# A change to a kernel

A Trainium2 kernel in raw Bass. Each change is traced through the code before it is run; then its result is given, and at the end why.

## The inputs

From the reference program:

~~~python
kernel_name = 'mk_adj_resnorm_d4_adj_128_a2f505'
~~~

The reference program's inputs, by name, type and shape:

~~~text
x: float32 [4096, 128]
adj: float32 [4096, 4096]
L0_gnn_beta: float32 [1]
L1_gnn_W1: float32 [128, 20]
L1_gnn_b1: float32 [20]
L1_gnn_W2: float32 [20, 20]
L1_gnn_b2: float32 [20]
L1_gnn_W3: float32 [20, 128]
L1_gnn_b3: float32 [128]
L2_gnn_W: float32 [128, 128]
L2_gnn_b: float32 [128]
L2_gnn_att_wl: float32 [128]
L2_gnn_att_wr: float32 [128]
L2_gnn_att_b: float32 [1]
L3_gnn_W: float32 [128, 128]
L3_gnn_B: float32 [128]
L3_gnn_mu: float32 [1]
L3_gnn_sigma: float32 [1]
~~~

## The kernel

This version passes the check below. Parts that the changes do not touch are left out, as marked.

~~~python
from contextlib import ExitStack
import concourse.bass as bass
# ... lines 3 to 8 stand in the diff
ACT = mybir.ActivationFunctionType
AX = mybir.AxisListType
P = 128
CH = 512
# ... lines 13 to 18 stand in the diff
R_FLOOR = 1e-15
ATANH_MAX = 0.9999899864196777
EDGE8 = 64.0
EDGE_PE = 2.0
CREDIT = 2
class Chain:
    def __init__(self, eng, sem):
        self.eng, self.sem, self.n = eng, sem, 0
    def mark(self, ins):
        ins.then_inc(self.sem, 1)
        self.n = self.n + 1
        return self.n
    def wait(self, n):
        self.eng.wait_ge(self.sem, n)
    def link(self, ins):
        self.wait(self.mark(ins))
def loop(eng, start, end, chains, body):
    at = [ch.n for ch, _ in chains]
    with eng.Fori(start, end) as i:
        for (ch, steps), n0 in zip(chains, at):
            ch.n = n0 + (i - start) * steps
        want = [ch.n for ch, _ in chains]
        body(i)
    for (ch, steps), n0 in zip(chains, at):
        ch.n = n0 + (end - start) * steps
def gnn_stack(nc, x, adj, beta, W1, b1, W2, b2, W3, b3, hW, hb, att_wl, att_wr, att_b,
              W, B, mu, sigma, out, LAYERS=4):
    import math
    N, D = x.shape
    F1 = W1.shape[1]
    NT = N // P
    NCH = N // CH
    KT = CH // P
    NP = NT // 2
    STG = 4
    NPC = NT // STG
    AUG = 12
# ... lines 56 to 59 left out
    with ctx:
# ... lines 61 to 66 left out
        adjT = sb("adjT", [P, NT, N], FP8)
        adjU = adjT[:, :, :].bitcast(U8)
        A = sb("A", [P, NT, D])
        T = sb("T", [P, N])
# ... lines 71 to 78 left out
        par = sb("par", [P, 16])
        PS = ctx.enter_context(nc.psum_tensor("PS", [P, 8, 512], F32))
        PSrow = PS[:, :, :].rearrange("p b (k f) -> p (b k) f", f=P)
        used = {}
        def S(name):
            name = {"rho": "c1", "erho": "c2", "z": "u"}.get(name, name)
            if name not in used:
                used[name] = len(used)
                assert len(used) <= NS, name
            return scal[:, used[name], :]
        def area(start, size, dt=F32):
            return arena[:, start:start + size] if dt == F32 else arena[:, start:start + size].bitcast(dt)
        KW = 256
        R = area(0, 16 * KW).rearrange("p (t f) -> p t f", f=D)
        TMP = area(16 * KW, 16 * KW).rearrange("p (t f) -> p t f", f=D)
# ... lines 94 to 98 left out
        wv = X2L[:, 6 * P + 4:6 * P + 7]
        stage = [area(8 * KW * b, 8 * KW) for b in range(2)]
        stage4 = [s.rearrange("p (k x) -> p k x", k=KT) for s in stage]
        stage_hi = [s.bitcast(BF16).rearrange("p (k x two) -> p k x two", k=KT, two=2) for s in stage]
# ... lines 103 to 111 stand in the diff
        h_sb = [area((12 + 2 * b) * KW, 2 * KW) for b in range(2)]
        stack = area(32 * KW, 2 * KW)
        w_small = area(34 * KW, 2 * KW)
        NB = 4
        wh = [PS[:, 2 * b:2 * b + 2, :].rearrange("p b f -> p (b f)") for b in range(NB)]
        lnw = [area(4 * b * KW, 4 * KW) for b in range(NB)]
        isq = [area((16 + 4 * b) * KW, 4 * KW) for b in range(NB)]
# ... lines 119 to 124 stand in the diff
        wbuf = [area((8 + 4 * b) * KW, 4 * KW) for b in range(NW)]
        acc2 = [area((24 + 8 * b) * KW, 4 * KW) for b in range(2)]
        osb2 = area(28 * KW, 2 * KW)
        srow = [area((40 - 10 * b) * KW, 2 * KW) for b in range(2)]
        Trow = T[:, :].rearrange("p (t f) -> p t f", f=D)
        fin = [A[:, 16 * b:16 * (b + 1), :].rearrange("p t f -> p (t f)") for b in range(2)]
        hs3 = [area(8 * KW * s, 8 * KW, BF16).rearrange("p (t f) -> p t f", f=D) for s in range(3)]
        numT_d = dram("numT", [P, N])
        row_d = dram("row_scalar", [NT, P])
        x_d = dram("x_spill", [P, NT * D])
        h_d = dram("h_spill", [P, NT * D])
        f_d = dram("factor", [N, N])
        f_tiles = f_d.rearrange("(g j p) (c x) -> g c p j x", j=4, p=P, x=CH)
        f_pairs = f_d.rearrange("(g j p) (c x) -> g c p j x", j=2, p=P, x=CH)
# ... lines 139 to 151 stand in the diff
            "rows_in", "srow_in", "factor_in0", "factor_in1",
            "sig_ready", "tile_weighed", "tf_ready", "c_ready", "c_used", "c_added",
            "u_ready", "u_free", "h_read", "o2_copied", "o2_stored", "o2_bank_free",
            "mask_ready", "agg3_ready", "agg3_free", "out_stored", "spilled")}
        xv = x.rearrange("(t p) f -> p t f", p=P)
        adj_v = adj.rearrange("(c k i) (q x) -> c q i k x", k=KT, i=P, x=STG * P)
# ... lines 158 to 161 left out
        NFP = 2 * NF
        def fin_reader(c, q, back):
            k = c * NQ + q - back
            uppers = sum(1 for i in range(k + 1) if i % NQ <= i // NQ)
# ... lines 166 to 172 stand in the diff
        def _(sp):
            asked = [0]
            def serve(fn, n=1):
                asked[0] += 1
                sp.wait_ge(s["dma_asked"], asked[0])
                fn().then_inc(s["dma_answered"], 16)
            sp.dma_start(A[:, :, :], xv).then_inc(s["x_loaded"], 16)
            for col, v in ((BETA, beta), (ATTB, att_b), (MU, mu), (SIG, sigma)):
# ... lines 181 to 207 stand in the diff
            sp.dma_start(T[:, :], numT_d).then_inc(s["z_loaded"], 16)
            if LAYERS > 1:
                sp.wait_ge(s["z_free"], NCH + 1)
                sp.dma_start(w_small[:, 0:F1], W1).then_inc(s["weights1_loaded"], 16)
                for l, (w, f) in enumerate(((W2, F1), (W3, D))):
# ... lines 213 to 215 left out
            if LAYERS > 2:
                sp.dma_start(Wb, hW).then_inc(s["weights2_loaded"], 16)
                for k, (v, rows) in enumerate(((hb, hbB), (att_wl, wlB), (att_wr, wrB))):
                    sp.dma_start(rows, v.partition_broadcast(P)).then_inc(s["weights2_loaded"], 16)
# ... lines 220 to 223 left out
                sp.dma_start(h_d, A[:, :, :].rearrange("p t f -> p (t f)")).then_inc(s["hr_stored"], 16)
                serve(lambda: sp.dma_start(row_d, srow_sb[0:NT, :]))
                sp.wait_ge(s["dma_answered"], 16 * asked[0])
                sp.wait_ge(s["hr_stored"], 16)
                def store2(c):
                    sp.wait_ge(s["o2_copied"], c + 1)
                    sp.dma_start(numT_d[:, bass.ds(c * CH, CH)], osb2).then_inc(s["o2_stored"], 16)
# ... lines 231 to 242 left out
                for c in range(NCH):
                    for g in range(2 * (c + 1)):
                        if n == NFP - 2:
# ... lines 246 to 250 left out
                            sp.dma_start(T[:, :], h_d).then_inc(s["rows_in"], 16)
# ... lines 252 to 270 left out
                sp.dma_start(Aflat[:, 0:N // 2], numT_d[:, 0:N // 2]).then_inc(s["mt_loaded0"], 16)
                store2(NCH - 1)
                sp.wait_ge(s["o2_stored"], 16 * NCH + 16)
                sp.dma_start(Aflat[:, N // 2:], numT_d[:, N // 2:]).then_inc(s["mt_loaded1"], 16)
                if LAYERS > 3:
                    sp.wait_ge(s["u_free"], NCH + 1)
                    sp.dma_start(X2[:, 0:P], W).then_inc(s["weights3_loaded"], 16)
                    sp.dma_start(X2[:, P:2 * P], B.partition_broadcast(P)).then_inc(s["weights3_loaded"], 16)
# ... lines 279 to 281 left out
            sp.dma_start(out.rearrange("(t p) f -> p t f", p=P), A[:, :, :]).then_inc(s["out_stored"], 16)
            sp.wait_ge(s["out_stored"], 16)
        @block.gpsimd
        def _(pool):
# ... lines 286 to 296 left out
            def add(n, buf):
                pool.wait_ge(s["masked_ready"], n + 1)
                pool.wait_ge(s["masked_added"], n + CREDIT)
                pool.tensor_tensor(acc0, acc0, ebuf[buf], ALU.add).then_inc(s["masked_added"], 1)
            def chunk(c):
                pool.wait_ge(s["z_ready"], c + 1)
                pool.wait_ge(s["masked_ready"], c * NP + 1)
                pool.tensor_tensor(acc0, ebuf[0], ones[:, 0:1].to_broadcast([P, 2 * CH]), ALU.mult).then_inc(s["masked_added"], 1)
                add(c * NP + 1, 1)
                def pairs(m):
                    add(c * NP + 2 * m, 0)
                    add(c * NP + 2 * m + 1, 1)
                loop(pool, 1, NP // 2, [], pairs)
            pool.sem_inc(s["masked_added"], CREDIT)
            loop(pool, 0, NCH, [], chunk)
            if LAYERS > 2:
# ... lines 313 to 325 left out
                def chunk2(c, par_):
# ... lines 327 to 333 left out
                    def pairs(m):
                        for b in range(NW):
                            add2(c * NP + NW * m + b, b, acc)
                    loop(pool, 1, NP // NW, [], pairs)
                pool.sem_inc(s["c_added"], NW)
# ... lines 339 to 343 left out
        def _(pe):
            asked = [0]
            copies = [0]
            def ask_wait():
                asked[0] += 1
                pe.wait_ge(s["pe_asked"], asked[0])
            def transposes(src, dst=None):
                for t in range(NT):
                    last = nc.tensor.transpose(PSrow[:, t, :], src(t), ident[:, :])
                return last
            columns = [0]
            def to_columns(src):
                for t in range(NT):
                    ins = nc.tensor.transpose(PSrow[:, t, :], src(t), ident[:, :])
                    if t % (NT // 2) == NT // 2 - 1:
                        ins.then_inc(s["columns_ready"], 1)
                columns[0] += 2
            def project(w):
                for t in range(NT):
                    if t % (NT // 2) == 0:
                        pe.wait_ge(s["columns_copied"], columns[0] - 1 + t // (NT // 2))
# ... lines 365 to 369 left out
            pe.sem_inc(s["tp_ready"], 2 * CREDIT)
            pe.sem_inc(s["masked_used"], CREDIT)
            pe.sem_inc(s["z_ready"], 1)
            pe.wait_ge(s["const_done"], 1)
            ask_wait()
# ... lines 375 to 382 stand in the diff
                if jp % 2 == 0:
                    pe.wait_ge(s[f"piece_in{q % 2}"], 16 * (c * (NPC // 2) + q // 2 + 1))
                pe.wait_ge(s["tp_free"], c * NP + jp + 1)
                for jj in range(2):
                    J = 2 * jp + jj
                    for k in range(KT):
                        last = nc.tensor.transpose(tp[:, jj, k * P:(k + 1) * P],
                                                   stage_hi[q % 2][:, k, (J % STG) * P:(J % STG + 1) * P, 1],
                                                   identb[:, :])
                last.then_inc(s["tp_ready"], 1)
            def cosines(c, jp):
                n = c * NP + jp
# ... lines 395 to 409 stand in the diff
                    for jj in range(2):
                        J = 2 * jp + jj
                        last = nc.tensor.matmul(PS[:, 6, :], A[:, J, :], ebuf[jp % 2][:, jj * CH:(jj + 1) * CH],
                                                start=(J == 0), stop=(J == NT - 1))
                    last.then_inc(s["masked_used"], 1)
                    if more:
                        build(c + 1, jp)
                pe.wait_ge(s["masked_added"], (c + 1) * NP + CREDIT)
                pe.wait_ge(s["z_free"], c + 1)
                for k in range(KT):
                    for half in range(2):
                        last = nc.tensor.matmul(PS[:, 7, k:k + 1], acc0[:, half * CH + k * P:half * CH + (k + 1) * P],
                                                ones[:, 0:1], start=(half == 0), stop=(half == 1))
# ... lines 423 to 428 stand in the diff
            ask_wait()
            for t in range(NT):
                last = nc.tensor.matmul(PS[:, 0, 0:P], ones[:, :], A[:, t, :], start=(t == 0), stop=(t == NT - 1))
            last.then_inc(s["pe_answered"], 1)
            ask_wait()
            pe.wait_ge(s["z_loaded"], 16)
            transposes(tile_T).then_inc(s["pe_answered"], 1)
            if LAYERS > 1:
# ... lines 437 to 444 stand in the diff
                pe.sem_inc(s["t20_ready"], CREDIT)
                for l in range(3):
                    F = D if l == 2 else F1
                    wl = stack[0:3 * F1, (0, 64, 128)[l]:(0, 64, 128)[l] + F]
                    hs = hs1[l % 2]
                    def agg(c, half):
                        pe.wait_ge(s["agg_copied"], l * NCH + c + 1)
                        for J in range(NT):
                            last = nc.tensor.matmul(PS[0:3 * F1, half, :], hs[:, J, :],
                                                    adjT[:, J, c * CH:(c + 1) * CH],
                                                    start=(J == 0), stop=(J == NT - 1))
                        last.then_inc(s["agg_ready"], 1)
                    def mix(c, half):
# ... lines 458 to 461 left out
                        if l < 2:
                            pe.wait_ge(s["mixed_copied"], l * NCH + c + 1 + CREDIT)
                            pe.wait_ge(s["split_ready"], l * NCH + c + 1)
                            for k in range(KT):
                                last = nc.tensor.transpose(PS[:, 4 + half, k * F1:(k + 1) * F1],
                                                           h_sb[half][0:F1, k * P:(k + 1) * P], ident[0:F1, 0:F1])
                            last.then_inc(s["t20_ready"], 1)
# ... lines 469 to 474 left out
                ask_wait()
                transposes(tile_T).then_inc(s["pe_answered"], 1)
            if LAYERS > 2:
                ask_wait()
                nc.tensor.transpose(PS[:, 0, 0:P], Wb, ident[:, :])
                nc.tensor.matmul(PS[:, 1, 0:3], Wb, vcols, start=True, stop=True).then_inc(s["pe_answered"], 1)
                ask_wait()
# ... lines 482 to 484 left out
                for t in range(NT):
                    last = nc.tensor.matmul(PS[:, 0, 3 * t:3 * t + 3], tile_T(t), wv, start=True, stop=True)
                last.then_inc(s["extra_ready"], 1)
                ask_wait()
                pe.wait_ge(s["proj_copied"], 2)
                to_columns(lambda t: TMP[:, t, :])
                ask_wait()
                pe.wait_ge(s["columns_copied"], columns[0])
                nc.tensor.transpose(PS[0:NT, 7, 0:P], S("sc_i"), ident[:, :]).then_inc(s["pe_answered"], 1)
                ask_wait()
# ... lines 495 to 502 stand in the diff
                n = 0
                for c in range(NCH):
                    for g in range(2 * (c + 1)):
                        if n >= NB:
                            pe.wait_ge(s["artanh_ready"], n - NB + 1)
                        for jj in range(2):
                            J = 2 * g + jj
# ... lines 510 to 512 left out
                            last = nc.tensor.matmul(o, augS[0:AUG, J * P:(J + 1) * P], augM[0:AUG, c * CH:(c + 1) * CH],
                                                    start=False, stop=True)
                        last.then_inc(s["dist_ready"], 1)
                        n += 1
                pe.sem_inc(s["c_used"], NW)
                pe.sem_inc(s["u_ready"], 2)
                low = []
                def mirror(c, jp):
# ... lines 521 to 525 left out
                    for jj in range(2):
                        for k in range(KT):
                            last = nc.tensor.transpose(
# ... lines 529 to 531 left out
                    last.then_inc(s["tf_ready"], 1)
                    low.append(c * NP + jp)
                def u_sums(c):
                    pe.wait_ge(s["c_added"], (c + 1) * NP + NW)
                    pe.wait_ge(s["u_free"], c + 1)
                    for k in range(KT):
                        for half in range(2):
                            last = nc.tensor.matmul(PS[:, 7, k:k + 1],
                                                    acc2[c % 2][:, half * CH + k * P:half * CH + (k + 1) * P],
                                                    ones[:, 0:1], start=(half == 0), stop=(half == 1))
                    last.then_inc(s["u_ready"], 1)
                pe.wait_ge(s["rows_in"], 16)
                pe.wait_ge(s["artanh_ready"], NFP)
                for c in range(NCH):
                    for jp in range(NP):
# ... lines 547 to 552 left out
                        for jj in range(2):
                            J = 2 * jp + jj
                            last = nc.tensor.matmul(PS[:, 5 + c % 2, :], Trow[:, J, :],
                                                    wbuf[jp % NW][:, jj * CH:(jj + 1) * CH],
                                                    start=(J == 0), stop=(J == NT - 1))
                        last.then_inc(s["c_used"], 1)
# ... lines 559 to 564 left out
                for t in range(NT):
                    if t % (NT // 2) == 0:
                        pe.wait_ge(s[f"mt_loaded{t // (NT // 2)}"], 16)
                    ins = nc.tensor.transpose(PSrow[:, t, :], A[:, t, :], ident[:, :])
                    if t % (NT // 2) == NT // 2 - 1:
                        ins.then_inc(s["m_ready"], 1)
            if LAYERS > 3:
                ask_wait()
# ... lines 573 to 580 stand in the diff
                    for part in range(3):
                        for J in range(NT):
                            last = nc.tensor.matmul(PS[:, half, :], hs3[part][:, J, :],
# ... lines 584 to 590 stand in the diff
        @block.scalar
        def _(act):
            asked = [0]
            steps = Chain(act, s["act_step"])
# ... lines 595 to 598 left out
            def share(make):
                asked[0] += 1
                act.wait_ge(s["act_asked"], asked[0])
                for t in range(DT, NT):
                    last = make(t)
                last.then_inc(s["act_answered"], 1)
# ... lines 605 to 611 left out
            def normalise():
                share(lambda t: nc.scalar.activation(A[:, t, :], R[:, t, :], ACT.Identity,
                                                     scale=col("rstd", t), bias=col("shift", t)))
            halves = [0]
            def columns_copy():
                for h in range(2):
                    halves[0] += 1
                    act.wait_ge(s["columns_ready"], halves[0])
                    nc.scalar.copy(T[:, h * (N // 2):(h + 1) * (N // 2)],
                                   PS[:, 4 * h:4 * h + 4, :].rearrange("p b f -> p (b f)"))\
                        .then_inc(s["columns_copied"], 1)
            def sqrt(name):
                fn(S("y0"), S(name), ACT.Sqrt)
# ... lines 625 to 671 stand in the diff
                columns_copy()
                act.sem_inc(s["agg_copied"], CREDIT)
                act.sem_inc(s["mixed_copied"], CREDIT)
                for l in range(3):
                    if l == 2 and LAYERS > 2:
                        sqrt("ss")
                        fn(S("y2"), S("y1"), ACT.Tanh)
                    F = D if l == 2 else F1
                    bias = par[0:F, (B1C, B2C, B3C)[l]:(B1C, B2C, B3C)[l] + 1]
# ... lines 681 to 684 left out
                    def relu(c, half):
                        act.wait_ge(s["mixed_ready"], l * NCH + c + 1)
                        if l < 2:
                            act.wait_ge(s["t20_ready"], l * NCH + c + 1)
                            dst = h_sb[half][0:F, :]
                        else:
                            dst = T[:, bass.ds(c * CH, CH)]
# ... lines 692 to 704 left out
            if LAYERS > 2:
# ... lines 706 to 718 left out
                fn(S("y1"), S("y0"), ACT.Ln, bias=1.0)
                fn(S("y2"), S("y0"), ACT.Ln, scale=-1.0, bias=1.0)
                squares("x2", R)
                columns_copy()
# ... lines 723 to 732 stand in the diff
                    nc.scalar.activation(lnw[b], wh[b], ACT.Ln, scale=-2.0).then_inc(s["lnw_ready"], 1)
                def ln_w1(n, b):
                    nc.scalar.activation(isq[b], wh[b], ACT.Ln, scale=-2.0, bias=par[:, NEG1:NEG1 + 1])\
                        .then_inc(s["lnw1_ready"], 1)
                def inverse_root(n, b):
                    act.wait_ge(s["expo_ready"], n + 1)
                    nc.scalar.activation(isq[b], isq[b], ACT.Exp, scale=-0.5).then_inc(s["isq_ready"], 1)
                def ln_1p(n, b):
                    act.wait_ge(s["sn_ready"], n + 1)
                    nc.scalar.activation(wh[b], wh[b], ACT.Ln, scale=-2.0, bias=1.0).then_inc(s["ln1p_ready"], 1)
                def turn(n, b, ahead=2):
                    if ahead == 2:
                        ln_w(n + 2, (b + 2) % NB)
                    ln_1p(n, b)
                    if ahead == 2:
                        ln_w1(n + 2, (b + 2) % NB)
                    if ahead >= 1:
                        inverse_root(n + 1, (b + 1) % NB)
                act.sem_inc(s["o2_stored"], 16)
                act.sem_inc(s["o2_bank_free"], 2)
# ... lines 753 to 757 left out
                def turns(m):
                    for b in range(NB):
                        turn(NB * m + b, b)
# ... lines 761 to 763 left out
                def sigmoids(c, m):
                    for b in range(NW):
                        J = NW * m + b
                        act.wait_ge(s["tile_weighed"], c * NT + J + 1)
                        nc.scalar.activation(sig[b], srow[c % 2], ACT.Sigmoid,
                                             bias=S("sc_j")[:, bass.ds(J, 1)]).then_inc(s["sig_ready"], 1)
                def copy2(c):
                    act.wait_ge(s["c_used"], (c + 1) * NP + NW)
                    act.wait_ge(s["o2_stored"], 16 * c + 16)
                    nc.scalar.copy(osb2, PS[:, 5 + c % 2, :]).then_inc(s["o2_copied"], 1)
                    act.wait_ge(s["o2_copied"], c + 1)
                    act.sem_inc(s["o2_bank_free"], 1)
# ... lines 776 to 800 left out
            if LAYERS > 3:
# ... lines 802 to 804 left out
                def out3(c, half):
                    act.wait_ge(s["agg3_ready"], c + 1)
                    nc.scalar.copy(T[:, bass.ds(c * CH, CH)], PS[:, half, :]).then_inc(s["agg3_free"], 1)
                act.sem_inc(s["agg3_free"], CREDIT)
# ... lines 809 to 814 left out
        def _(dve):
            steps = Chain(dve, s["dve_step"])
# ... lines 817 to 819 left out
            def bc(sc):
                return sc.unsqueeze(2).to_broadcast([P, NT, D])
# ... lines 822 to 828 left out
                dve.sem_inc(s["pe_asked"], 1)
# ... lines 830 to 832 left out
            def pe_do():
                pe_ask()
                pe_answer()
            def dma_do(wait=True):
                n_dma[0] += 1
                dve.sem_inc(s["dma_asked"], 1)
                if wait:
                    dve.wait_ge(s["dma_answered"], 16 * n_dma[0])
            def tt(o, a, b, op):
                link(V.tensor_tensor(o, a, b, op))
            def ts(o, a, s1, op0, s2=None, op1=ALU.bypass):
                link(V.tensor_scalar(o, a, s1, s2, op0, op1))
# ... lines 845 to 850 left out
            def dots(name, a, b, n=NT, waits=None, scratch=TMP):
# ... lines 852 to 860 left out
            def squares(name, src, first=None):
                dve.sem_inc(s["act_asked"], 1)
# ... lines 863 to 866 left out
            def scaled(dst, src, name):
                dve.sem_inc(s["act_asked"], 1)
                tt(dst[:, 0:DT, :], src[:, 0:DT, :], S(name)[:, 0:DT].unsqueeze(2).to_broadcast([P, DT, D]), ALU.mult)
                act_join()
            def by_tiles(dst, a, name, b, n=NT):
                for t in range(n):
                    ins = V.scalar_tensor_tensor(out=dst(t), in0=a(t), scalar=col(name, t), in1=b(t),
# ... lines 874 to 883 left out
            def layer_norm():
# ... lines 885 to 898 left out
                dve.sem_inc(s["act_asked"], 1)
# ... lines 900 to 903 left out
            def split3(dst, src, rest):
# ... lines 905 to 907 left out
                tt(rest, rest, dst[1], ALU.subtract)
                link(V.tensor_copy(dst[2], rest))
            dve.wait_ge(s["x_loaded"], 16)
            dots("ss", tiles(A), tiles(A))
            ts(S("ss"), S("ss"), TINY_NORM ** 2, ALU.max)
# ... lines 913 to 927 stand in the diff
                V.tensor_scalar(adjU[:, bass.ds(2 * jp, 2), bass.ds(c * CH, CH)],
                                PS[:, 4 + par_, :].bitcast(BF16).rearrange("p (j x) -> p j x", j=2),
                                EDGE8, None, ALU.mult).then_inc(s["tp_free"], 1)
            def product(c, jp, par_):
                n = c * NP + jp
                dve.wait_ge(s["cos_sum_ready"], n + 1)
                dve.wait_ge(s["guard_ready"], n + 1)
                V.tensor_tensor(rbuf[par_], PS[:, 2 * par_:2 * par_ + 2, :].rearrange("p b f -> p (b f)"),
                                rbuf[par_], ALU.mult).then_inc(s["cos_free"], 1)
            def mask(c, jp, par_):
                dve.wait_ge(s["exp_ready"], c * NP + jp + 1 + CREDIT)
# ... lines 939 to 974 stand in the diff
            pe_do()
            ts(S("z"), S("z"), EDGE8 * NO_NEIGHBOUR * N, ALU.add)
            rec(S("z"), S("z"))
            tt(R, PSrow, bf(csum), ALU.add)
            by_tiles(tiles(R), tiles(R), "z", tiles(A))
# ... lines 980 to 1018 left out
            if LAYERS > 1:
# ... lines 1020 to 1028 left out
                dve.sem_inc(s["split_ready"], CREDIT)
                restc = [area((16 + b) * KW, KT * F1).rearrange("p (k f) -> p k f", f=F1) for b in range(2)]
                for l in range(2):
                    nxt = hs1[(l + 1) % 2]
                    def split(c, half):
# ... lines 1034 to 1036 left out
                        dve.sem_inc(s["split_ready"], 1)
# ... lines 1038 to 1050 left out
            if LAYERS > 2:
# ... lines 1052 to 1061 left out
                dots("x2", tiles(R), tiles(R), waits=s["proj_copied"])
# ... lines 1063 to 1098 left out
                dve.sem_inc(s["hr_asked"], 1)
# ... lines 1100 to 1128 left out
                    V.tensor_copy(tM[:, :, o + 3:o + 5], half[:, :, 0:2])
                    link(V.tensor_copy(tM[:, :, o + 5], half[:, :, 0]))
                dve.wait_ge(s["row_copied"], 2)
                dma_do(False)
# ... lines 1133 to 1138 stand in the diff
                def norm(n, b):
                    dve.wait_ge(s["isq_ready"], n + 1)
                    V.scalar_tensor_tensor(out=wh[b], in0=wh[b], scalar=0.5, in1=isq[b],
                                           op0=ALU.add, op1=ALU.mult).then_inc(s["sn_ready"], 1)
# ... lines 1143 to 1146 left out
                def product(m, b):
                    dve.wait_ge(s["artanh_ready"], NB * m + b + 1)
                    dve.wait_ge(s[f"factor_stored{b % 2}"], 16 * (2 * m + b // 2) + 16)
                    V.scalar_tensor_tensor(out=fac[b % 2], in0=lnw[b], scalar=ATANH2_MAX, in1=isq[b],
                                           op0=ALU.min, op1=ALU.mult).then_inc(s["factor_ready"], 1)
                def turns(m, first=False, last=False):
                    for b in range(NB):
                        n = NB * m + b
                        back = not (first and b == 0)
                        if back:
                            artanh2(n - 1, (b - 1) % NB)
                        if not (last and b >= NB - 2):
                            guard(n + 2, (b + 2) % NB)
                        norm(n, b)
                        if back:
                            product(m - 1 if b == 0 else m, (b - 1) % NB)
                for b in range(2):
                    dve.sem_inc(s[f"factor_stored{b}"], 16)
                dve.sem_inc(s["factor_ready"], NB)
# ... lines 1166 to 1173 left out
                dve.sem_inc(s["tile_weighed"], NW)
                dve.sem_inc(s["u_free"], 1)
                def weigh(c, q, b, factor_of, ready=None):
                    n = c * NP + 2 * q
                    for h in range(2):
# ... lines 1179 to 1182 left out
                        for jj in range(2):
                            dve.wait_ge(s["sig_ready"], 2 * (n + h) + jj + 1)
# ... lines 1185 to 1193 left out
                def take_u(c):
                    dve.wait_ge(s["u_ready"], c + 3)
                    V.tensor_copy(S("u")[:, c * KT:(c + 1) * KT], PS[:, 7, 0:KT]).then_inc(s["u_free"], 1)
# ... lines 1197 to 1271 left out
            if LAYERS > 3:
                def masks(c):
                    m = adjU[:, :, bass.ds(c * CH, CH)]
                    link(V.tensor_scalar(m, m, 0.5 * EDGE8, EDGE8, ALU.is_lt, ALU.mult))
                    for k in range(KT):
                        d = adjU[:, bass.ds(c * KT + k, 1), bass.ds(c * CH + k * P, P)]
                        ins = V.tensor_tensor(d, d, not_i[:, :].unsqueeze(1), ALU.mult)
                    ins.then_inc(s["mask_ready"], 1)
# ... lines 1280 to 1284 left out
                def split_h(g):
# ... lines 1286 to 1289 left out
                    tt(restf, restf, parts[0], ALU.subtract)
                    link(V.tensor_copy(parts[1], restf))
                    tt(restf, restf, parts[1], ALU.subtract)
                    link(V.tensor_copy(parts[2], restf))
                for g in range(NCH):
# ... lines 1295 to 1301 stand in the diff
                tt(par[:, T0:T0 + 1], par[:, T2:T2 + 1], par[:, T1:T1 + 1], ALU.subtract)
                act_do()
                tt(par[:, T2:T2 + 1], par[:, SIG:SIG + 1], par[:, SIG:SIG + 1], ALU.mult)
                ts(par[:, T2:T2 + 1], par[:, T2:T2 + 1], -2.0, ALU.mult)
                rec(par[:, T2:T2 + 1], par[:, T2:T2 + 1])
# ... lines 1307 to 1309 left out
                dve.wait_ge(s["agg3_free"], NCH + CREDIT)
# ... lines 1311 to 1336 left out
~~~

## The check

Each version is built for the chip and then run in the instruction-level simulator with its race detector on. The run must end, and the outputs must be finite and agree with the reference within bounds. A version can fail by a data race, a semaphore race, a deadlock, NaN or inf, wrong values, a read of memory that it has not written, or a refusal by the build. The simulator fills memory that was never written with NaN and refuses most reads of bytes that still belong to an earlier tile.

## Change 1, to the kernel above

~~~diff
--- before.py
+++ after.py
@@ -3,6 +3,7 @@
 from concourse import mybir
 F32 = mybir.dt.float32
 BF16 = mybir.dt.bfloat16
+F16 = mybir.dt.float16
 FP8 = mybir.dt.float8e4
 U8 = mybir.dt.uint8
 ALU = mybir.AluOpType
@@ -13,6 +14,7 @@
 COS_EPS = 1e-7
 NO_NEIGHBOUR = 1e-30
 TINY_NORM = 1e-13
+XS = 2.0 ** 12
 LN_EPS = 1e-5
 EPS = 1e-15
 MAXNORM = 0.999
@@ -103,9 +105,11 @@
         rbuf = [area((16 + 4 * b) * KW, 4 * KW) for b in range(2)]
         ebuf = [area((24 + 4 * b) * KW, 4 * KW) for b in range(2)]
         acc0 = area(32 * KW, 4 * KW)
-        rho_b = area(36 * KW, 2 * KW)
+        rho_b = [area((36 + 4 * b) * KW, 2 * KW) for b in range(2)]
         osb = area(38 * KW, 2 * KW)
         mid = area(40 * KW, 2 * KW)
+        That = T[:, :].bitcast(F16)
+        hi, lo = That[:, 0:N], That[:, N:2 * N]
         hs1 = [area(KW * 4 * b, KW * 4, BF16)[:, 0:NT * 3 * F1].rearrange("p (t f) -> p t f", f=3 * F1)
                for b in range(2)]
         agg_sb = [area((8 + 2 * b) * KW, 2 * KW) for b in range(2)]
@@ -119,6 +123,8 @@
         fac = [area((32 + 4 * b) * KW, 4 * KW) for b in range(2)]
         augS = A[:, 0:16, :].rearrange("p t f -> p (t f)").bitcast(BF16)
         augM = A[:, 16:32, :].rearrange("p t f -> p (t f)").bitcast(BF16)
+        def aug_ps(k):
+            return PS[:, 4 * k:4 * k + 4, :].bitcast(BF16).rearrange("p b f -> p (b f)")[0:AUG, 0:N]
         augrows = [area((32 + k) * KW, NT * AUG // 2, BF16).rearrange("p (t a) -> p t a", a=AUG) for k in range(2)]
         NW = 4
         sig = [area(2 * b * KW, 2 * KW) for b in range(NW)]
@@ -139,13 +145,13 @@
         s = {n: sem(n) for n in (
             "x_loaded", "par_loaded", "const_ready", "const_done",
             "act_asked", "act_answered", "dve_step", "act_step", "pe_step",
-            "pe_asked", "pe_answered", "columns_ready", "columns_copied", "row_copied",
+            "pe_asked", "pe_answered", "columns_ready", "columns_copied", "row_copied", "low_ready", "part_ready", "ln_ready",
             "proj_ready", "proj_copied", "extra_ready", "aug_copied", "hr_asked", "hr_ready", "hr_stored",
             "weights1_loaded", "weights2_loaded", "weights3_loaded", "mt_loaded0", "mt_loaded1", "m_ready", "dma_asked", "dma_answered",
             "piece_in0", "piece_in1", "tp_ready", "tp_free",
             "cos_sum_ready", "cos_free", "guard_ready", "exp_ready", "masked_ready", "masked_used",
             "masked_added", "z_ready", "z_free", "out_bank_free", "osb_ready", "osb_stored",
-            "rho_in", "rho_used", "z_loaded",
+            "rho_in0", "rho_in1", "z_loaded",
             "agg_ready", "agg_copied", "mixed_ready", "mixed_copied", "t20_ready", "split_ready", "mix_free",
             "dist_ready", "guarded_w_ready", "lnw_ready", "lnw1_ready", "expo_ready", "isq_ready", "sn_ready",
             "ln1p_ready", "artanh_ready", "factor_ready", "factor_stored0", "factor_stored1",
@@ -166,7 +172,7 @@
             if k % NQ <= k // NQ:
                 return "tile_weighed", 4 * (k + 1) + NW
             return "tf_ready", 2 * (k + 1 - uppers)
-        BETA, NABS, ATTB, MU, SIG, Y2, GY, S0, T0, T1, B1C, B2C, B3C, T2, NEG1 = range(15)
+        BETA, NABS, ATTB, MU, SIG, Y2, GY, S0, T0, T1, B1C, B2C, B3C, T2, NEG1, BETAS = range(16)
         n_answers = {"scores": 7}
         block = ctx.enter_context(nc.Block())
         @block.sync
@@ -181,27 +187,31 @@
                 sp.dma_start(par[:, col:col + 1], v.partition_broadcast(P)).then_inc(s["par_loaded"], 16)
             for col, v, n in ((B1C, b1, F1), (B2C, b2, F1), (B3C, b3, D)):
                 sp.dma_start(par[0:n, col:col + 1], v.rearrange("(n a) -> n a", a=1)).then_inc(s["par_loaded"], 16)
-            serve(lambda: sp.dma_start(row_d, mid[0:NT, 0:P]))
             rows_flat = row_d.rearrange("t p -> (t p)")
-            def pieces(cc, first):
-                for q in range(NPC):
+            def pieces(cc, first, qs=range(NPC)):
+                for q in qs:
                     g = cc * NPC + q
                     sp.wait_ge(s["tp_ready"], 2 * g + 2)
                     sp.dma_start(stage4[q % 2], adj_v[bass.ds(cc, 1), q].rearrange("a i k x -> (a i) k x")
                                  if not first else adj_v[0, q]).then_inc(s[f"piece_in{q % 2}"], 16)
             def rho_load(c):
-                sp.wait_ge(s["rho_used"], c + 1)
-                sp.dma_start(rho_b, rows_flat[bass.ds(c * CH, CH)].partition_broadcast(P)).then_inc(s["rho_in"], 16)
+                if c >= 2:
+                    sp.wait_ge(s["guard_ready"], (c - 1) * NP)
+                sp.dma_start(rho_b[c % 2], rows_flat[c * CH:(c + 1) * CH].partition_broadcast(P))\
+                    .then_inc(s[f"rho_in{c % 2}"], 16)
             def store_out(c):
                 sp.wait_ge(s["osb_ready"], c + 1)
                 sp.dma_start(numT_d[:, bass.ds(c * CH, CH)], osb).then_inc(s["osb_stored"], 16)
+            pieces(0, True, range(2))
+            serve(lambda: sp.dma_start(row_d, mid[0:NT, 0:P]))
+            pieces(0, True, range(2, NPC))
             sp.wait_ge(s["dma_answered"], 16)
-            sp.wait_ge(s["columns_copied"], 2)
-            pieces(0, True)
             rho_load(0)
-            with sp.Fori(0, NCH - 1) as c:
+            rho_load(1)
+            for c in range(NCH - 1):
                 pieces(c + 1, False)
-                rho_load(c + 1)
+                if c + 2 < NCH:
+                    rho_load(c + 2)
                 store_out(c)
             store_out(NCH - 1)
             sp.wait_ge(s["osb_stored"], 16 * NCH + 16)
@@ -375,8 +385,8 @@
             nc.tensor.transpose(PS[0:NT, 7, 0:P], S("rho"), ident[:, :]).then_inc(s["pe_answered"], 1)
             ask_wait()
             pe.wait_ge(s["row_copied"], 1)
-            to_columns(lambda t: R[:, t, :])
-            pe.wait_ge(s["columns_copied"], columns[0])
+            to_columns(lambda t: TMP[:, t, :])
+            pe.wait_ge(s["low_ready"], 2)
             def build(c, jp):
                 tp = PS[:, 4 + jp % 2, :].bitcast(BF16).rearrange("p (j x) -> p j x", j=2)
                 q = jp // 2
@@ -395,15 +405,16 @@
                 pe.wait_ge(s["cos_free"], n + 1)
                 for jj in range(2):
                     J = 2 * jp + jj
-                    last = nc.tensor.matmul(PS[:, 2 * (jp % 2) + jj, :], T[:, J * P:(J + 1) * P],
-                                            T[:, bass.ds(c * CH, CH)], start=True, stop=True)
+                    for k, (a, b) in enumerate(((hi, hi), (hi, lo), (lo, hi))):
+                        last = nc.tensor.matmul(PS[:, 2 * (jp % 2) + jj, :], a[:, J * P:(J + 1) * P],
+                                                b[:, bass.ds(c * CH, CH)], start=(k == 0), stop=(k == 2))
                 last.then_inc(s["cos_sum_ready"], 1)
             def chunk0(c, more):
-                cosines(c, 0)
-                cosines(c, 1)
                 for jp in range(NP):
                     if jp + 2 < NP:
                         cosines(c, jp + 2)
+                    elif more:
+                        cosines(c + 1, jp + 2 - NP)
                     if jp == 0:
                         pe.wait_ge(s["out_bank_free"], c + 1)
                     pe.wait_ge(s["masked_ready"], c * NP + jp + 1)
@@ -423,6 +434,8 @@
                 last.then_inc(s["z_ready"], 1)
             for jp in range(NP):
                 build(0, jp)
+            cosines(0, 0)
+            cosines(0, 1)
             with pe.Fori(0, NCH - 1) as c:
                 chunk0(c, True)
             chunk0(NCH - 1, False)
@@ -437,8 +450,9 @@
                 ask_wait()
                 to_columns(lambda t: A[:, t, :])
                 pe.wait_ge(s["weights1_loaded"], 16 * 7)
-                pe.wait_ge(s["columns_copied"], columns[0])
                 for t in range(NT):
+                    if t % (NT // 2) == 0:
+                        pe.wait_ge(s["columns_copied"], columns[0] - 1 + t // (NT // 2))
                     last = nc.tensor.matmul(PS[:, t // 4, (t % 4) * F1:(t % 4 + 1) * F1], tile_T(t), w_small[:, 0:F1],
                                             start=True, stop=True)
                 last.then_inc(s["pe_answered"], 1)
@@ -495,8 +509,7 @@
                 pe.wait_ge(s["row_copied"], 2)
                 for aug in range(2):
                     for t in range(NT):
-                        last = nc.tensor.transpose(PS[:, 4 * aug:4 * aug + 4, :].bitcast(BF16)
-                                                   .rearrange("p b f -> p (b f)")[0:AUG, t * P:(t + 1) * P],
+                        last = nc.tensor.transpose(aug_ps(aug)[:, t * P:(t + 1) * P],
                                                    augrows[aug][:, t, :], identb[:, :])
                     last.then_inc(s["pe_answered"], 1)
                 pe.wait_ge(s["aug_copied"], 2)
@@ -573,8 +586,15 @@
                 to_columns(lambda t: A[:, t, :])
                 pe.wait_ge(s["weights3_loaded"], 32)
                 project(X2[:, 0:P])
-                ask_wait()
-                pe.sem_inc(s["pe_answered"], 1)
+                pe.wait_ge(s["mask_ready"], 1)
+                pe.wait_ge(s["agg3_free"], 1)
+                for g in range(NCH):
+                    pe.wait_ge(s["part_ready"], g + 1)
+                    for part in range(3):
+                        for J in range(g * KT, (g + 1) * KT):
+                            last = nc.tensor.matmul(PS[:, 0, :], hs3[part][:, J, :], adjT[:, J, 0:CH],
+                                                    start=(J == 0 and part == 0), stop=(J == NT - 1 and part == 2))
+                last.then_inc(s["agg3_ready"], 1)
                 def agg3(c, half):
                     pe.wait_ge(s["agg3_free"], c + 1)
                     pe.wait_ge(s["mask_ready"], c + 1)
@@ -584,7 +604,7 @@
                                                     adjT[:, J, c * CH:(c + 1) * CH],
                                                     start=(J == 0 and part == 0), stop=(J == NT - 1 and part == 2))
                     last.then_inc(s["agg3_ready"], 1)
-                for c in range(NCH):
+                for c in range(1, NCH):
                     agg3(c, c % 2)
                 ask_wait()
                 transposes(tile_T).then_inc(s["pe_answered"], 1)
@@ -625,47 +645,76 @@
             sqrt("ss")
             act.wait_ge(s["pe_answered"], 1)
             nc.scalar.copy(mid[0:NT, 0:P], PS[0:NT, 7, 0:P]).then_inc(s["row_copied"], 1)
-            columns_copy()
-            def guard(c, jp, par_, tile):
+            for h in range(2):
+                halves[0] += 1
+                act.wait_ge(s["columns_ready"], halves[0])
+                nc.scalar.activation(hi[:, h * (N // 2):(h + 1) * (N // 2)],
+                                     PS[:, 4 * h:4 * h + 4, :].rearrange("p b f -> p (b f)"), ACT.Copy, scale=XS)\
+                    .then_inc(s["columns_copied"], 1)
+            def guard_ln(c, cp, jp, par_):
                 n = c * NP + jp
                 act.wait_ge(s["exp_ready"], n + 1)
                 for jj in range(2):
-                    steps.mark(nc.scalar.activation(rbuf[par_][:, jj * CH:(jj + 1) * CH], rho_b, ACT.Ln,
-                                                    scale=S("erho")[:, bass.ds(2 * jp + jj, 1)], bias=1.0))
-                steps.wait(steps.n)
+                    nc.scalar.activation(rbuf[par_][:, jj * CH:(jj + 1) * CH], rho_b[cp], ACT.Ln,
+                                         scale=S("erho")[:, bass.ds(2 * jp + jj, 1)], bias=1.0)\
+                        .then_inc(s["ln_ready"], 1)
+            def guard_exp(n, par_):
+                act.wait_ge(s["ln_ready"], 2 * n + 2)
                 nc.scalar.activation(rbuf[par_], rbuf[par_], ACT.Exp, scale=-1.0).then_inc(s["guard_ready"], 1)
-            def exps(c, jp, par_):
-                n = c * NP + jp
+            def exps(n, par_):
                 act.wait_ge(s["cos_free"], n + 1 + CREDIT)
                 act.wait_ge(s["masked_used"], n + 1)
                 act.wait_ge(s["masked_added"], n + 1)
-                nc.scalar.activation(ebuf[par_], rbuf[par_], ACT.Exp, scale=par[:, BETA:BETA + 1],
+                nc.scalar.activation(ebuf[par_], rbuf[par_], ACT.Exp, scale=par[:, BETAS:BETAS + 1],
                                      bias=par[:, NABS:NABS + 1]).then_inc(s["exp_ready"], 1)
-            def chunk0(c):
-                act.wait_ge(s["rho_in"], 16 * (c + 1))
-                guard(c, 0, 0, 0)
-                guard(c, 1, 1, 1)
-                def pairs(m):
-                    for h in range(2):
-                        exps(c, 2 * m + h, h)
-                        guard(c, 2 * m + 2 + h, h, 0)
-                loop(act, 0, NP // 2 - 1, [(steps, 4)], pairs)
-                act.wait_ge(s["guard_ready"], (c + 1) * NP)
-                act.sem_inc(s["rho_used"], 1)
-                for h in range(2):
-                    exps(c, NP - 2 + h, h)
+            def copy_out(c):
                 act.wait_ge(s["masked_used"], (c + 1) * NP + CREDIT)
                 act.wait_ge(s["osb_stored"], 16 * c + 16)
                 nc.scalar.copy(osb, PS[:, 6, :]).then_inc(s["osb_ready"], 1)
                 act.wait_ge(s["osb_ready"], c + 1)
                 act.sem_inc(s["out_bank_free"], 1)
-            act.sem_inc(s["rho_used"], 1)
+            def chunk0(k, cp, first=False, last=False):
+                c = 2 * k + cp
+                def turn(jp, h, ahead=2):
+                    n = c * NP + jp
+                    exps(n, h)
+                    if ahead >= 1:
+                        guard_exp(n + 1, 1 - h)
+                    if ahead == 2:
+                        guard_ln(c, cp, jp + 2, h)
+                turn(0, 0, 0)
+                if not first:
+                    copy_out(c - 1)
+                guard_exp(c * NP + 1, 1)
+                guard_ln(c, cp, 2, 0)
+                turn(1, 1)
+                def turns(m):
+                    turn(2 * m, 0)
+                    turn(2 * m + 1, 1)
+                loop(act, 1, NP // 2 - 1, [], turns)
+                for h in range(2):
+                    turn(NP - 2 + h, h, 0 if last and h else 1)
+                    if not last:
+                        if h == 0:
+                            act.wait_ge(s[f"rho_in{1 - cp}"], 16 * (k + 1 + cp))
+                        guard_ln(c + 1, 1 - cp, h, h)
             act.sem_inc(s["out_bank_free"], 1)
             act.sem_inc(s["osb_stored"], 16)
             act.sem_inc(s["exp_ready"], CREDIT)
             act.wait_ge(s["const_done"], 1)
             nc.scalar.preload_act_table_set("natural_log_exp_and_others")
-            loop(act, 0, NCH, [(steps, 2 * NP)], chunk0)
+            act.wait_ge(s["rho_in0"], 16)
+            guard_ln(0, 0, 0, 0)
+            guard_exp(0, 0)
+            guard_ln(0, 0, 1, 1)
+            chunk0(0, 0, first=True)
+            chunk0(0, 1)
+            with act.Fori(1, NCH // 2 - 1) as k:
+                chunk0(k, 0)
+                chunk0(k, 1)
+            chunk0(NCH // 2 - 1, 0)
+            chunk0(NCH // 2 - 1, 1, last=True)
+            copy_out(NCH - 1)
             sqrt("var")
             normalise()
             if LAYERS > 1:
@@ -723,10 +772,8 @@
                 act.wait_ge(s["pe_answered"], n_answers["scores"])
                 nc.scalar.copy(srow_sb[0:NT, :], PS[0:NT, 7, 0:P]).then_inc(s["row_copied"], 1)
                 act.wait_ge(s["hr_stored"], 16)
-                for k, dst in enumerate((augS, augM)):
-                    act.wait_ge(s["pe_answered"], n_answers["scores"] + 1 + k)
-                    nc.scalar.copy(dst[0:AUG, :], PS[:, 4 * k:4 * k + 4, :].bitcast(BF16)
-                                   .rearrange("p b f -> p (b f)")[0:AUG, 0:N]).then_inc(s["aug_copied"], 1)
+                act.wait_ge(s["pe_answered"], n_answers["scores"] + 1)
+                nc.scalar.copy(augS[0:AUG, :], aug_ps(0)).then_inc(s["aug_copied"], 1)
                 def ln_w(n, b):
                     act.wait_ge(s["guarded_w_ready"], n + 1)
                     act.wait_ge(s["factor_ready"], n + 1)
@@ -913,15 +960,22 @@
             sqrt(S("rho"), "ss")
             rec(S("rho"), S("rho"))
             ts(S("erho"), S("rho"), COS_EPS, ALU.mult)
-            tt(R, A[:, :, :], bc(S("rho")), ALU.mult)
+            tt(TMP, A[:, :, :], bc(S("rho")), ALU.mult)
             dve.wait_ge(s["par_loaded"], 16 * 7)
             ts(par[:, T0:T0 + 1], par[:, BETA:BETA + 1], -1.0, ALU.mult)
             tt(par[:, NABS:NABS + 1], par[:, T0:T0 + 1], par[:, BETA:BETA + 1], ALU.min)
+            ts(par[:, BETAS:BETAS + 1], par[:, BETA:BETA + 1], 1.0 / (XS * XS), ALU.mult)
             dve.wait_ge(s["const_done"], 1)
             pe_do()
             dve.wait_ge(s["row_copied"], 1)
             dma_do(False)
             pe_ask()
+            for h in range(2):
+                dve.wait_ge(s["columns_copied"], h + 1)
+                cols = slice(h * (N // 2), (h + 1) * (N // 2))
+                V.scalar_tensor_tensor(out=lo[:, cols], in0=PS[:, 4 * h:4 * h + 4, :].rearrange("p b f -> p (b f)"),
+                                       scalar=XS, in1=hi[:, cols], op0=ALU.mult, op1=ALU.subtract)\
+                    .then_inc(s["low_ready"], 1)
             def evacuate(c, jp, par_):
                 n = c * NP + jp
                 dve.wait_ge(s["tp_ready"], n + 1 + 2 * CREDIT)
@@ -939,36 +993,41 @@
                 e = ebuf[par_].rearrange("p (j x) -> p j x", j=2)
                 V.tensor_tensor(e, e, adjU[:, bass.ds(2 * jp, 2), bass.ds(c * CH, CH)], ALU.mult)\
                     .then_inc(s["masked_ready"], 1)
-            def chunk0(c, more):
+            def take_z(c):
+                dve.wait_ge(s["z_ready"], c + 2)
+                V.tensor_copy(S("z")[:, bass.ds(c * KT, KT)], PS[:, 7, 0:KT]).then_inc(s["z_free"], 1)
+            def chunk0(c, first=False, last=False):
                 dve.wait_ge(s["tp_free"], (c + 1) * NP + CREDIT)
-                product(c, 0, 0)
-                def turn(jp, h, evac=True):
-                    product(c, jp + 1, 1 - h)
+                def turn(jp, h, evac=True, ahead=True):
+                    if ahead:
+                        product(c, jp + 1, 1 - h)
                     mask(c, jp, h)
-                    if more and evac:
+                    if not last and evac:
                         evacuate(c + 1, jp - 1, 1 - h)
                 turn(0, 0, False)
                 turn(1, 1)
-                def pairs(m):
+                if not first:
+                    take_z(c - 1)
+                def turns(m):
                     turn(2 * m, 0)
                     turn(2 * m + 1, 1)
-                loop(dve, 1, NP // 2 - 1, [], pairs)
+                loop(dve, 1, NP // 2 - 1, [], turns)
                 turn(NP - 2, 0)
-                mask(c, NP - 1, 1)
-                if more:
-                    evacuate(c + 1, NP - 2, 0)
+                turn(NP - 1, 1, ahead=not last)
+                if not last:
                     evacuate(c + 1, NP - 1, 1)
-                dve.wait_ge(s["z_ready"], c + 2)
-                V.tensor_copy(S("z")[:, bass.ds(c * KT, KT)], PS[:, 7, 0:KT]).then_inc(s["z_free"], 1)
             dve.sem_inc(s["tp_free"], CREDIT)
             dve.sem_inc(s["cos_free"], CREDIT)
             dve.sem_inc(s["z_free"], 1)
             with dve.Fori(0, NP // 2) as m:
                 for h in range(2):
                     evacuate(0, 2 * m + h, h)
-            with dve.Fori(0, NCH - 1) as c:
-                chunk0(c, True)
-            chunk0(NCH - 1, False)
+            product(0, 0, 0)
+            chunk0(0, first=True)
+            with dve.Fori(1, NCH - 1) as c:
+                chunk0(c)
+            chunk0(NCH - 1, last=True)
+            take_z(NCH - 1)
             dve.wait_ge(s["z_free"], NCH + 1)
             pe_do()
             ts(csum, PS[:, 0, 0:P], EDGE8 * NO_NEIGHBOUR, ALU.mult)
@@ -1133,6 +1192,8 @@
                 pe_ask()
                 pe_answer()
                 pe_answer()
+                dve.wait_ge(s["hr_stored"], 16)
+                V.tensor_copy(augM[0:AUG, :], aug_ps(1)).then_inc(s["aug_copied"], 1)
                 def guard(n, b):
                     dve.wait_ge(s["dist_ready"], n + 1)
                     V.tensor_scalar(wh[b], wh[b], -0.5 * W_FLOOR, None, ALU.min).then_inc(s["guarded_w_ready"], 1)
@@ -1295,7 +1356,7 @@
                     if g % (NCH // 2) == 0:
                         dve.wait_ge(s["proj_ready"], 3 + g // (NCH // 2))
                     split_h(g)
-                pe_do()
+                    dve.sem_inc(s["part_ready"], 1)
                 link(V.memset(par[:, T2:T2 + 1], R_FLOOR))
                 rec(par[:, T2:T2 + 1], par[:, T2:T2 + 1])
                 rec(par[:, T1:T1 + 1], par[:, MU:MU + 1])
~~~

### Trace

1. Hunks in order.
 - Names: F16 dtype, XS = 4096.
 - `rho_b` becomes two slots, 36..38 and 40..42 KW. `hi`/`lo` are fp16 halves of T.
 - `aug_ps(k)` names banks 4k..4k+3.
 - Semaphores: adds low_ready, part_ready, ln_ready, rho_in0/1; drops rho_in and rho_used. par gains column BETAS.
 - SP: pieces 0 and 1 load early; rho loads are gated on guard_ready.
 - PE: columns come from TMP; three fp16 matmuls per cosine tile; cosines run across chunks.
 - PE layer 1: half-wise column wait. Layer 4: chunk 0 aggregates per group `g`.
 - ACT: hi copy, split guard, rotated chunk loop, one aug copy moved away.
 - DVE: lo write, product ahead, take_z delayed, augM copy, part_ready.

2. Sizes: `augM = A[:, 16:32]` and eight PSUM banks of four tiles suggest NT=32, so N=4096, NCH=8, NP=16, KT=4, NPC=8. T holds 4096 fp32 per partition, hence 8192 fp16; hi takes 0..4095 and lo 4096..8191, disjoint. `range(16)` yields sixteen names for sixteen columns of par.

3. Is the early stage load safe? Stages are 0..16 KW, formerly shared with R. The normalised rows now go to TMP (16..32 KW), and the printed `dots` scratch is TMP. SP waits tp_ready 2 and 4 for g=0,1; PE gives 2*CREDIT=4. Piece 2 waits 6, that is builds 0 and 1 of stage 0 complete. The removed `columns_copied` wait guarded R, which is no longer written there. Constant setup on Pool is left out.

4. TMP against rbuf/ebuf: ACT's first `guard_ln` writes rbuf[0] at 16 KW. Before it ACT waited columns_ready 1 and 2, so all 32 transposes of TMP have completed. ebuf follows later on the same chain.

5. rho_b[1] is the bytes of `mid`. The DMA reading mid is the served one, and `sp.wait_ge(s["dma_answered"], 16)` precedes `rho_load(1)`. ACT wrote mid before row_copied. The overlap is ordered.

6. Hi/lo: PE transposes banks 0-3, then 4-7. ACT writes hi half h and increments columns_copied; DVE waits h+1, then reads the same banks and hi and writes lo. ACT may read banks 4-7 while DVE reads 0-3, which are different banks. PE waits low_ready 2 before build or cosines; DVE had waited both copies, so this covers ACT too. The PSUM operand is one input and the outputs are in SBUF, so the PSUM rules hold.

7. Values: rows have norm at most 1, so hi is at most 4096 and lo at most about 2, inside fp16. hi·hi + hi·lo + lo·hi omits only lo·lo, about 2^-22 relative. The sum is scaled by XS², and BETAS = beta/XS² undoes that. The guard 1/(1+eps·rho·rho) multiplies and is unaffected. Start is on k==0 and stop on k==2, in one bank, with no other group between. BETAS is written after par_loaded and linked; exps on ACT sits behind cos_free, from DVE's later product.

8. ACT guards, counts. Prologue: ln(0), exp(0), ln(1). Chunk 0: exps(0), exp(1), ln(2), exps(1), exp(2), ln(3). Each guard_exp(n) waits ln_ready 2n+2 with only ln 0..n issued, so no later increment can fill the count. ln(n) waits exp_ready n+1 with credit 2, so exps(n-2) has freed rbuf[n%2]. Loop m=1..6 runs jp 2..13, the last issuing ln(15). Turn 14 does exp(15), then ln(16); turn 15 does exp(16), then ln(17). The next chunk opens with exps(16), copy_out, exp(17), ln(18). In chunk 7 the final turn has ahead 0 and 128 guards exist.

9. rho reuse: rho_load(2) waits guard_ready 16, so guard_exp(15) completed, itself behind ln_ready 32; slot 0 has no more readers. ACT waits: k=0 cp=0, rho_in1 ≥ 16; k=0 cp=1, rho_in0 ≥ 32 (load of chunk 2); k=3 cp=0, rho_in1 ≥ 64 (chunks 1,3,5,7). Chunk 6 needs rho_in0 64 at k=2 cp=1. All match.

10. Can the rotated loops deadlock? End of chunk c: DVE turn 15 does product(c,16), needing cosines(c+1,0), which PE issues at jp=14, and guard_exp(16), which ACT issues after exps(15). exps(15) needs product 15 (DVE turn 14) and masked_used/added of tile 13. None needs mask 15. PE at jp=15 does cosines(c+1,1) after product 15. No cycle.
 Chunk start: PE z matmuls of c-1 wait z_free c, met by take_z(c-2) in chunk c-1. PE jp=0 waits out_bank_free c+1, from copy_out(c-1), which ACT reaches after exps(c,0). That needs product(c,0), already done. copy_out needs masked_used c·NP+2, all of chunk c-1, and osb_stored from store_out(c-2), issued in SP iteration c-2. Exps(c,2) needs Pool's first op of chunk c, behind z_ready c+1, which take_z(c-1) does not gate.
 DVE turn 1 evacuates (c+1,0), built at PE jp=0 after mask(c,0). That closes too. take_z(7) waits z_ready 9 = 1+8.
 SP: rho_load(c+2) before store_out(c) needs only guards of chunk c, which depend on store_out(c-2).

11. Evacuations: turn jp evacuates jp-1 in parity 1-h; turn 15 takes 14 in parity 0, then 15 in parity 1. build(c+1,jp) needs evac(jp-2), done in turn jp-1. Sixteen per chunk.

12. Layer 1 projection: columns[0]=4, waits are 3 at t=0 and 4 at t=16. Tiles 0..15 write banks 0-3 while ACT may read 4-7. Bank sets stay apart and T's first half is complete.

13. augM: DVE takes both answers, waits hr_stored 16, and reads banks 4-7; ACT reads 0-3. A bf16 PSUM read is legal. PE waits aug_copied 2, the sum of both increments, so which lands first is immaterial. Left-out ACT readers of A before that point are not visible.

14. Layer 4: part_ready g+1 follows split_h(g), whose last operation is linked, so the parts have landed. Bank 0 held projection tiles 0..3, which are group 0 by the KT=4 layout; part_ready 1 means that read is over. Is split_h(g) limited to group g and to DVE? Its first lines are left out; the halved proj_ready wait fits that. Start occurs at J=0, part 0; stop at J=31, part 2, last in the g, part, J order. agg3(1) uses bank 1 after part_ready 8, and agg3_free 2 is the initial credit. The removed ask on PE matches the removed `pe_do()`; the only named absolute answer count, scores=7, comes earlier.

15. Weighing: no fault follows from the printed lines. The riskiest new access is rho_b[1] over mid together with the slot reuse, closed by the dma_answered wait and by guard_ready ≥ (c-1)·NP. Next is bank 0 in layer 4, closed by part_ready. Residual doubt lies in the left-out constant setup and split_h. The forecast is a pass.

Verdict before the run: it passes the check (chance of passing: 84 in 100).

### Result

The version passed the check.

## Why change 1 passed

A near version failed with a semaphore race:

~~~text
SemaphoreRace: Activation (I-1179) waits for semaphore $148 rho_in >= 16, which can be met by SP (I-79) (incremented it to 16) and also by SP (I-80) (incremented it to 32): on hardware the wait may pass after either.
~~~

From that version to this one (the hunks that bear on the fault; 4 others are left out):

~~~diff
--- before.py
+++ after.py
@@ -152,5 +152,5 @@
             "cos_sum_ready", "cos_free", "guard_ready", "exp_ready", "masked_ready", "masked_used",
             "masked_added", "z_ready", "z_free", "out_bank_free", "osb_ready", "osb_stored",
-            "rho_in", "z_loaded",
+            "rho_in0", "rho_in1", "z_loaded",
             "agg_ready", "agg_copied", "mixed_ready", "mixed_copied", "t20_ready", "split_ready", "mix_free",
             "dist_ready", "guarded_w_ready", "lnw_ready", "lnw1_ready", "expo_ready", "isq_ready", "sn_ready",
@@ -199,5 +199,5 @@
                     sp.wait_ge(s["guard_ready"], (c - 1) * NP)
                 sp.dma_start(rho_b[c % 2], rows_flat[c * CH:(c + 1) * CH].partition_broadcast(P))\
-                    .then_inc(s["rho_in"], 16)
+                    .then_inc(s[f"rho_in{c % 2}"], 16)
             def store_out(c):
                 sp.wait_ge(s["osb_ready"], c + 1)
@@ -675,5 +674,6 @@
                 act.wait_ge(s["osb_ready"], c + 1)
                 act.sem_inc(s["out_bank_free"], 1)
-            def chunk0(c, cp, first=False, last=False):
+            def chunk0(k, cp, first=False, last=False):
+                c = 2 * k + cp
                 def turn(jp, h, ahead=2):
                     n = c * NP + jp
@@ -697,5 +697,5 @@
                     if not last:
                         if h == 0:
-                            act.wait_ge(s["rho_in"], 16 * (c + 2))
+                            act.wait_ge(s[f"rho_in{1 - cp}"], 16 * (k + 1 + cp))
                         guard_ln(c + 1, 1 - cp, h, h)
             act.sem_inc(s["out_bank_free"], 1)
@@ -704,15 +704,15 @@
             act.wait_ge(s["const_done"], 1)
             nc.scalar.preload_act_table_set("natural_log_exp_and_others")
-            act.wait_ge(s["rho_in"], 16)
+            act.wait_ge(s["rho_in0"], 16)
             guard_ln(0, 0, 0, 0)
             guard_exp(0, 0)
             guard_ln(0, 0, 1, 1)
             chunk0(0, 0, first=True)
-            chunk0(1, 1)
-            with act.Fori(1, NCH // 2 - 1) as m:
-                chunk0(2 * m, 0)
-                chunk0(2 * m + 1, 1)
-            chunk0(NCH - 2, 0)
-            chunk0(NCH - 1, 1, last=True)
+            chunk0(0, 1)
+            with act.Fori(1, NCH // 2 - 1) as k:
+                chunk0(k, 0)
+                chunk0(k, 1)
+            chunk0(NCH // 2 - 1, 0)
+            chunk0(NCH // 2 - 1, 1, last=True)
             copy_out(NCH - 1)
             sqrt("var")
~~~

The change prefetches two rho rows: `rho_load(0)` and `rho_load(1)` are issued with no wait between them. That is where it could most easily break. In the near version both loads increment one semaphore, `rho_in`, and ACT waits `rho_in` >= 16. The message names exactly this: SP (I-79) or SP (I-80) can meet the wait, so ACT could read `rho_b[0]` before its row has landed. The DMA page gives the rule: completion is not FIFO per issuing engine, and two DMAs in flight on one semaphore can fill each other's count, so each in-flight slot needs its own.

Here `.then_inc(s[f"rho_in{c % 2}"], 16)` gives each slot its own semaphore. Within a slot, load c issues only after `sp.wait_ge(s["guard_ready"], (c - 1) * NP)`. That count is reached by guards ACT issues after its wait for load c-2, so the next increment cannot stand in for the earlier one. ACT's waits follow: `rho_in0` 16 first, then 16·(k+1+cp) on the other slot.

The near version also differs in four hunks that are not printed; the message names only `rho_in` and its two SP increments.

On a chip. No chip run of this version is shown, and a pass in the simulator leaves that open.

The trace in hindsight. The forecast was right. Step 9 decided it: it matched each slot's counts to its loads (16, 32, 64) and tied reuse to guard_ready, though it never asked whether two loads could meet one wait, the near version's fault. Step 15 ranked rho_b reuse over mid first, not that shared count.

Step 10 also holds where it says that Pool's first op of chunk c is "behind z_ready c+1, which take_z(c-1) does not gate": z_ready c+1 comes from PE's sums of chunk c-1, which wait z_free c, met by take_z(c-2), as the step itself says earlier. No cycle follows.

Steps 3, 13 and 14 rested partly on left-out lines (Pool setup, readers of A, the start of split_h); the pass settles those doubts for the simulator only.

To carry over. When a single-buffered DMA load becomes a two-slot prefetch, check whether two loads can be in flight on one semaphore; if a wait counts only one of them, each slot needs its own count, and the increment of its next load must be ordered after the wait on its previous one or after the increment of that previous load.
